# A change to a kernel

A Trainium2 kernel in raw Bass. Each change is traced through the code before it is run; then its result is given, and at the end why.

## The inputs

From the reference program:

~~~python
kernel_name = 'mk_adj_ffn_d1_adj_r2_36823b'
_drawn_inputs = setup_inputs
def setup_inputs(seed: int=0):
    np.random.seed(seed)
    _w = jnp.asarray
    def _rec_inputs():
        import jax
        import jax.numpy as jnp
        _gk = jax.random.key(seed)
        x = -0.0002928 + 1 * jax.random.normal(jax.random.fold_in(_gk, 1), (128, 64, 128), jnp.float32)
        _a = jax.random.bernoulli(jax.random.fold_in(_gk, 2), 0.125, (64, 64))
        _a = jnp.logical_or(_a, jnp.swapaxes(_a, -1, -2))
        _a = jnp.logical_or(_a, jnp.eye(64, dtype=bool))
        adj = _a.astype(jnp.int32)
        return (x, adj)
    x, adj = _rec_inputs()
    def _L0_gnn_setup():
        import jax, jax.numpy as jnp
        import numpy as np
        ALPHA = 0.2
        NEG_INF = -1000000000000.0
        key = jax.random.key(seed)
        k1, k2, k3, k4, k5 = jax.random.split(key, 5)
        B, N, C_in, C_out = (8, 1024, 128, 128)
        inp = jax.random.normal(k1, (B, N, C_in), dtype=jnp.float32)
        adj = jax.random.randint(k2, (N, N), 0, 2, dtype=jnp.int32)
        limit = 1.414 * np.sqrt(6.0 / (C_in + C_out))
        W1 = jax.random.uniform(k3, (C_in, C_out), jnp.float32, -limit, limit)
        W2 = jax.random.uniform(k4, (C_in, C_out), jnp.float32, -limit, limit)
        W3 = jax.random.uniform(k5, (C_in, C_out), jnp.float32, -limit, limit)
        return {'inp': inp, 'adj': adj, 'W1': W1, 'W2': W2, 'W3': W3}
    _L0_gnn_all = _L0_gnn_setup()
    _L0_gnn_in = {k: v for k, v in _L0_gnn_all.items() if k in ('W1', 'W2', 'W3')}
    del _L0_gnn_all
    def _L0_ffn_setup():
        import jax, jax.numpy as jnp
        import numpy as np
        N_EXPERTS = 8
        TOP_K = 2
        key = jax.random.key(seed)
        ks = jax.random.split(key, 5)
        B, T, C, E, H = (8, 1024, 128, 8, 341)
        scale = 1.0 / np.sqrt(C)
        return {'x': jax.random.normal(ks[0], (B, T, C), dtype=jnp.float32), 'router_w': jax.random.normal(ks[1], (E, C), dtype=jnp.float32) * scale, 'w1': jax.random.normal(ks[2], (E, H, C), dtype=jnp.float32) * scale, 'w2': jax.random.normal(ks[3], (E, C, H), dtype=jnp.float32) * (1.0 / np.sqrt(H)), 'w3': jax.random.normal(ks[4], (E, H, C), dtype=jnp.float32) * scale}
    _L0_ffn_all = _L0_ffn_setup()
    _L0_ffn_in = {k: v for k, v in _L0_ffn_all.items() if k in ('router_w', 'w1', 'w2', 'w3')}
    del _L0_ffn_all
    return {'x': x, 'adj': adj, 'L0_gnn_W1': _L0_gnn_in['W1'], 'L0_gnn_W2': _L0_gnn_in['W2'], 'L0_gnn_W3': _L0_gnn_in['W3'], 'L0_ffn_router_w': _L0_ffn_in['router_w'], 'L0_ffn_w1': _L0_ffn_in['w1'], 'L0_ffn_w2': _L0_ffn_in['w2'], 'L0_ffn_w3': _L0_ffn_in['w3']}
def setup_inputs(seed=0):
    import zlib
    import numpy as np
    out = dict(_drawn_inputs(seed))
    spreads = {}
    factors = {}
    for name, (base, spread) in spreads.items():
        noise = np.random.default_rng([zlib.crc32(name.encode()), seed]).standard_normal(out[name].shape)
        drawn = base * np.exp(spread * noise) if base else spread * noise
        out[name] = jnp.asarray(drawn.astype(out[name].dtype))
    for name, factor in factors.items():
        out[name] = (out[name] * factor).astype(out[name].dtype)
    return out
~~~

## The kernel

This version passes the check below.

~~~python
from contextlib import ExitStack
import concourse.bass as bass
from concourse import mybir
BATCH, N, C = 128, 64, 128
E, H = 8, 341
P = 128
T = BATCH * N
BT = 512
NB = T // BT
TI = BT // P
FULL = H // P
REST = H - FULL * P
PURE = E * FULL
MIXED = -(-E * REST // P)
CH = PURE + MIXED
LAG = 4
ALPHA, NEG, EPS, TOP_EPS = 0.2, 1e12, 1e-5, 1e-9
TINY = 2.0 ** -126
SEGMENTS = []
for _k in range(MIXED):
    _p = 0
    while _p < P:
        _e = min((_k * P + _p) // REST, E - 1)
        _end = P if _e == E - 1 else min(P, (_e + 1) * REST - _k * P)
        SEGMENTS.append((_k, _p, _end, _e))
        _p = _end
SOON = 2
LATE_DMAS = 1 + len(SEGMENTS)
IDLE = range(29, 34)
HEAD = 18
def kernel_body(nc, x, adj, gnn_w1T, gnn_w2T, gnn_w3, routerT, w1T, w3T, w2, outT):
    fp32, fp32r, i32 = mybir.dt.float32, mybir.dt.float32r, mybir.dt.int32
    ALU, ACT, X = mybir.AluOpType, mybir.ActivationFunctionType, mybir.AxisListType.X
    PE, DVE, SCA, POOL, SP = nc.tensor, nc.vector, nc.scalar, nc.gpsimd, nc.sync
    x_blocks = x.rearrange("(b t p) c -> p b t c", t=TI, p=P)
    gate_rows = [nc.dram_tensor(f"gate_rows{i}", (E, BT), fp32).ap() for i in range(2)]
    with ExitStack() as ctx:
        def sb(name, shape, dt=fp32):
            return ctx.enter_context(nc.sbuf_tensor(name, shape, dt))
        def pair(name, shape, dt=fp32, n=2):
            return [sb(f"{name}{i}", shape, dt) for i in range(n)]
        def bank(name):
            return ctx.enter_context(nc.psum_tensor(name, [P, BT], fp32))
        def sem(name):
            return ctx.enter_context(nc.semaphore(name))
        ident = sb("ident", [P, P])
        adj_sb = sb("adj_sb", [P, N], i32)
        mask = sb("mask", [P, TI, N])
        no_edge = sb("no_edge", [P, TI, N])
        tie = sb("tie", [P, TI, E, E])
        minus_half, eps = sb("minus_half", [P, TI]), sb("eps", [P, TI])
        g1T, g2T, g3 = sb("g1T", [P, C]), sb("g2T", [P, C]), sb("g3", [P, C])
        scores_w = sb("scores_w", [P, C])
        rw = sb("rw", [P, P])
        rw_hi, rw_lo = sb("rw_hi", [P, P], fp32r), sb("rw_lo", [P, P], fp32r)
        w1_hi, w1_lo = sb("w1_hi", [P, CH, P], fp32r), sb("w1_lo", [P, CH, P], fp32r)
        w3_hi, w3_lo = sb("w3_hi", [P, CH, P], fp32r), sb("w3_lo", [P, CH, P], fp32r)
        w2_hi, w2_lo = sb("w2_hi", [P, CH, P], fp32r), sb("w2_lo", [P, CH, P], fp32r)
        gate = pair("gate", [P, E + MIXED, BT])
        w1_in = gate[1][:, 0:6, :].rearrange("p a b -> p (a b)")[:, 0:CH * P].rearrange("p (c k) -> p c k", k=P)
        w3_in = gate[1][:, 6:12, :].rearrange("p a b -> p (a b)")[:, 0:CH * P].rearrange("p (c k) -> p c k", k=P)
        w2_in = gate[0][:, E:E + 6, :].rearrange("p a b -> p (a b)")[:, 0:CH * P].rearrange("p (c k) -> p c k", k=P)
        x_in = pair("x_in", [P, TI, C])
        stats = sb("stats", [P, TI, 6])
        apart, squares = sb("apart", [P, TI]), sb("squares", [P, TI])
        mean, var_eps, rstd = sb("mean", [P, TI]), sb("var_eps", [P, TI]), sb("rstd", [P, TI])
        xn = sb("xn", [P, TI, C])
        xnT = sb("xnT", [P, BT])
        qT = sb("qT", [P, BT])
        v = sb("v", [P, TI, C])
        small_e = sb("small_e", [P, TI, N])
        scores = sb("scores", [P, TI, N])
        row_max = sb("row_max", [P, TI])
        probs = sb("probs", [P, TI, P])
        row_sum = sb("row_sum", [P, TI])
        row_scale = sb("row_scale", [P, TI])
        probsT = sb("probsT", [P, TI, P])
        att = sb("att", [P, TI, C])
        x2 = pair("x2", [P, TI, C])
        mean2, var_eps2, rstd2 = sb("mean2", [P, TI]), sb("var_eps2", [P, TI]), sb("rstd2", [P, TI])
        xn2 = sb("xn2", [P, TI, C])
        xT_hi, xT_lo = pair("xT_hi", [P, BT], fp32r), pair("xT_lo", [P, BT], fp32r)
        logitsT = sb("logitsT", [P, BT])
        logits = sb("logits", [P, TI, E])
        top = sb("top", [P, TI])
        shifted = sb("shifted", [P, TI, E])
        expo = sb("expo", [P, TI, E])
        total = sb("total", [P, TI])
        prob = sb("prob", [P, TI, E])
        above = sb("above", [P, TI, E, E])
        rank = sb("rank", [P, TI, E])
        gates = sb("gates", [P, TI, E])
        gatesT = sb("gatesT", [TI * E, P])
        act = pair("act", [P, BT])
        gated = pair("gated", [P, BT])
        hid = pair("hid", [P, BT], n=4)
        hid_hi, hid_lo = pair("hid_hi", [P, BT], fp32r, 4), pair("hid_lo", [P, BT], fp32r, 4)
        y_out = sb("y_out", [P, BT])
        h1_ps, h3_ps = [bank("h1_ps0"), bank("h1_ps1")], [bank("h3_ps0"), bank("h3_ps1")]
        y_ps = bank("y_ps")
        A, B, D = bank("att_ps0"), bank("att_ps1"), bank("router_ps")
        gnn_in, adj_in, x_arrived = sem("gnn_in"), sem("adj_in"), sem("x_arrived")
        w1_arrived, w3_arrived, w2_arrived = sem("w1_arrived"), sem("w3_arrived"), sem("w2_arrived")
        pool_step, ident_set, consts_set, masks_set = (sem(n) for n in ("pool_step", "ident_set", "consts_set", "masks_set"))
        wprod_ps, wprod_set, edges_set = sem("wprod_ps"), sem("wprod_set"), sem("edges_set")
        hi_split, lo_split_dve, lo_split_pool = sem("hi_split"), sem("lo_split_dve"), sem("lo_split_pool")
        att_step = sem("att_step")
        moments_set, rstd_set, xn_set, xT_ps, xT_set = (sem(n) for n in ("moments_set", "rstd_set", "xn_set", "xT_ps", "xT_set"))
        q_ps, q_set, v_ps, v_set, e_ps = (sem(n) for n in ("q_ps", "q_set", "v_ps", "v_set", "e_ps"))
        small_set, leaky_set, kept_set, masked_set, shifted_set = (sem(n) for n in ("small_set", "leaky_set", "kept_set", "masked_set", "shifted_set"))
        probs_set, scale_set, pT_ps, pT_set, pv_ps = (sem(n) for n in ("probs_set", "scale_set", "pT_ps", "pT_set", "pv_ps"))
        att_set, x2_set = sem("att_set"), sem("x2_set")
        router_step = sem("router_step")
        moments2_set, rstd2_set, xn2_set, x2T_ps, xhi_set = (sem(n) for n in ("moments2_set", "rstd2_set", "xn2_set", "x2T_ps", "xhi_set"))
        xlo_set, lgT_ps, lgT_set, lg_ps, lg_shifted = (sem(n) for n in ("xlo_set", "lgT_ps", "lgT_set", "lg_ps", "lg_shifted"))
        lg_exp, gates_set, gT_ps, gT_set = (sem(n) for n in ("lg_exp", "gates_set", "gT_ps", "gT_set"))
        rows_written, gate_soon, gate_late = sem("rows_written"), sem("gate_soon"), sem("gate_late")
        h1_done, h3_done, act_set, gated_set = (sem(n) for n in ("h1_done", "h3_done", "act_set", "gated_set"))
        hid_set, hhi_set, hlo_set, w2_done = (sem(n) for n in ("hid_set", "hhi_set", "hlo_set", "w2_done"))
        y_set, out_stored = sem("y_set"), sem("out_stored")
        graphs = [slice(0, N), slice(N, P)]
        def own_scores(at):
            return B[at, :].rearrange("p (t m) -> p t m", t=TI)[:, :, at]
        block = ctx.enter_context(nc.Block())
        def wait(eng, s, count):
            if not isinstance(count, int) or count > 0:
                eng.wait_ge(s, count)
        def over_blocks(eng, start, prepare, multiply, finish=None):
            def turn(b, par, chunks=True, next_block=True, block_after=True):
                for c in range(CH):
                    if chunks:
                        multiply(b, par, c)
                    if next_block:
                        prepare(b + 1, 1 - par, CH + c)
                    if block_after:
                        prepare(b + 2, par, c)
                    if chunks and finish:
                        finish(b, par, c)
            start()
            steps = [k for k in range(2 * CH) if k not in IDLE]
            for i, k in enumerate(steps):
                prepare(0, 0, k)
                if 0 <= i - HEAD < CH:
                    prepare(1, 1, i - HEAD)
            for k in range(len(steps) - HEAD, CH):
                prepare(1, 1, k)
            turn(0, 0)
            with eng.Fori(0, (NB - 4) // 2) as i:
                turn(i * 2 + 1, 1)
                turn(i * 2 + 2, 0)
            turn(NB - 3, 1)
            turn(NB - 2, 0, block_after=False)
            turn(NB - 1, 1, next_block=False, block_after=False)
        @block.sync
        def _(sp):
            def load_x(n, par):
                wait(sp, moments_set, n)
                sp.dma_start(x_in[par][:], x_blocks[:, n] if isinstance(n, int) else
                             x_blocks[:, bass.ds(n, 1)].rearrange("p b t c -> p (b t) c")).then_inc(x_arrived, 16)
            def load_gates(n, par):
                sp.wait_ge(gT_set, n + 1)
                sp.dma_start(gate_rows[par].rearrange("e (t p) -> t e p", t=TI), gatesT[:]).then_inc(rows_written, 16)
                sp.wait_ge(rows_written, n * 16 + 16)
                if isinstance(n, int) and n == 0:
                    sp.wait_ge(lo_split_dve, 3)
                    sp.wait_ge(lo_split_pool, 1)
                for e0, e1, signal in ((0, SOON, gate_soon), (SOON, E, gate_late)):
                    sp.dma_start(gate[par][:, e0:e1, :].rearrange("p e t -> p (e t)"),
                                 gate_rows[par][e0:e1].rearrange("e t -> (e t)").partition_broadcast(P)).then_inc(signal, 16)
                for k, p0, p1, e in SEGMENTS:
                    sp.dma_start(gate[par][p0:p1, E + k, :],
                                 gate_rows[par][e].partition_broadcast(p1 - p0)).then_inc(gate_late, 16)
            def store_out(n):
                sp.wait_ge(y_set, n + 1)
                sp.dma_start(outT[:, bass.ds(n * BT, BT)], y_out[:]).then_inc(out_stored, 16)
            def start():
                load_x(0, 0)
                sp.dma_start(g1T[:], gnn_w1T).then_inc(gnn_in, 16)
                sp.dma_start(g2T[:], gnn_w2T).then_inc(gnn_in, 16)
                sp.dma_start(g3[:], gnn_w3).then_inc(gnn_in, 16)
                sp.dma_start(rw[:], routerT).then_inc(gnn_in, 16)
                sp.dma_start(adj_sb[0:N, :], adj).then_inc(adj_in, 16)
                sp.dma_start(adj_sb[N:P, :], adj).then_inc(adj_in, 16)
                sp.dma_start(w1_in, w1T.rearrange("c (k h) -> c k h", h=P)).then_inc(w1_arrived, 16)
                sp.dma_start(w3_in, w3T.rearrange("c (k h) -> c k h", h=P)).then_inc(w3_arrived, 16)
                sp.dma_start(w2_in, w2.rearrange("(k h) c -> h k c", h=P)).then_inc(w2_arrived, 16)
                load_x(1, 1)
                load_x(2, 0)
                load_gates(0, 0)
            def turn(b, par, load=True, gates=True):
                if load:
                    load_x(b + 3, 1 - par)
                if not isinstance(b, int) or b > 0:
                    store_out(b - 1)
                if gates:
                    load_gates(b + 1, 1 - par)
            start()
            turn(0, 0)
            with sp.Fori(0, (NB - 4) // 2) as i:
                turn(i * 2 + 1, 1)
                turn(i * 2 + 2, 0)
            turn(NB - 3, 1, load=False)
            turn(NB - 2, 0, load=False)
            turn(NB - 1, 1, load=False, gates=False)
            store_out(NB - 1)
            sp.wait_ge(out_stored, NB * 16)
        @block.tensor
        def _(pe):
            def split_product(out, hi_w, lo_w, hi_x, lo_x, start=True, stop=True):
                PE.matmul(out, hi_w, hi_x, start=start, stop=False, skip_group_check=True)
                PE.matmul(out, hi_w, lo_x, start=False, stop=False, skip_group_check=True)
                return PE.matmul(out, lo_w, hi_x, start=False, stop=stop, skip_group_check=True)
            def prepare(n, par, k):
                if k == 5:
                    pe.wait_ge(xn_set, n + 1)
                    wait(pe, pT_set, n)
                    for t in range(TI):
                        last = PE.transpose(A[:, t * P:(t + 1) * P], xn[:, t, :], ident[:])
                    last.then_inc(xT_ps, 1)
                if k == 7:
                    pe.wait_ge(xT_set, n + 1)
                    wait(pe, att_set, n)
                    PE.matmul(B[:], scores_w[:], xnT[:], start=True, stop=True).then_inc(q_ps, 1)
                if k == 8:
                    for t in range(TI):
                        last = PE.matmul(A[:, t * P:(t + 1) * P], xnT[:, t * P:(t + 1) * P], g3[:],
                                         start=True, stop=True, skip_group_check=True)
                    last.then_inc(v_ps, 1)
                if k == 9:
                    pe.wait_ge(q_set, n + 1)
                    for t in range(TI):
                        at = slice(t * P, (t + 1) * P)
                        last = PE.matmul(B[:, at], qT[:, at], xnT[:, at], start=True, stop=True,
                                         skip_group_check=True)
                    last.then_inc(e_ps, 1)
                if k == 14:
                    pe.wait_ge(probs_set, n + 1)
                    pe.wait_ge(v_set, n + 1)
                    for t in range(TI):
                        last = PE.transpose(A[:, t * P:(t + 1) * P], probs[:, t, :], ident[:])
                    last.then_inc(pT_ps, 1)
                if k == 15:
                    pe.wait_ge(pT_set, n + 1)
                    for t in range(TI):
                        last = PE.matmul(B[:, t * P:(t + 1) * P], probsT[:, t, :], v[:, t, :],
                                         start=True, stop=True, skip_group_check=True)
                    last.then_inc(pv_ps, 1)
                if k == 23:
                    pe.wait_ge(xn2_set, n + 1)
                    wait(pe, gT_set, n)
                    for t in range(TI):
                        last = PE.transpose(D[:, t * P:(t + 1) * P], xn2[:, t, :], ident[:])
                    last.then_inc(x2T_ps, 1)
                if k == 25:
                    pe.wait_ge(xlo_set, n + 1)
                    if isinstance(n, int) and n == 0:
                        pe.wait_ge(lo_split_dve, 1)
                    split_product(D[:], rw_hi[:], rw_lo[:], xT_hi[par][:], xT_lo[par][:]).then_inc(lgT_ps, 1)
                if k == 27:
                    pe.wait_ge(lgT_set, n + 1)
                    for t in range(TI):
                        last = PE.transpose(D[:, t * P:(t + 1) * P], logitsT[:, t * P:(t + 1) * P], ident[:])
                    last.then_inc(lg_ps, 1)
                if k == 39:
                    pe.wait_ge(gates_set, n + 1)
                    PE.transpose(D[0:TI * E, 0:P], gates[:].rearrange("p t e -> p (t e)"),
                                 ident[:]).then_inc(gT_ps, 1)
            def start():
                pe.wait_ge(gnn_in, 64)
                PE.matmul(B[:, 0:C], g1T[:], g2T[:], start=True, stop=True).then_inc(wprod_ps, 1)
                pe.wait_ge(ident_set, 1)
                pe.wait_ge(wprod_set, 1)
            def multiply(b, par, c):
                g, i = b * CH + c, par * CH + c
                if c == 0:
                    pe.wait_ge(xlo_set, b + 1)
                    if isinstance(b, int) and b == 0:
                        pe.wait_ge(lo_split_dve, 3)
                wait(pe, act_set, g - 1)
                split_product(h1_ps[i % 2][:], w1_hi[:, c, :], w1_lo[:, c, :],
                              xT_hi[par][:], xT_lo[par][:]).then_inc(h1_done, 1)
                wait(pe, gated_set, g - 1)
                split_product(h3_ps[i % 2][:], w3_hi[:, c, :], w3_lo[:, c, :],
                              xT_hi[par][:], xT_lo[par][:]).then_inc(h3_done, 1)
                if c >= LAG:
                    pe.wait_ge(hlo_set, g - LAG + 1)
                    if c == LAG:
                        if isinstance(b, int) and b == 0:
                            pe.wait_ge(lo_split_pool, 1)
                        wait(pe, y_set, b)
                    split_product(y_ps[:], w2_hi[:, c - LAG, :], w2_lo[:, c - LAG, :],
                                  hid_hi[(i - LAG) % 4][:], hid_lo[(i - LAG) % 4][:],
                                  start=(c == LAG), stop=False).then_inc(w2_done, 1)
                    if c == LAG:
                        for t in range(TI):
                            PE.matmul(y_ps[:, t * P:(t + 1) * P], x2[par][:, t, :], ident[:],
                                      start=False, stop=False, skip_group_check=True)
                elif not isinstance(b, int) or b > 0:
                    tail_product(b, par, c)
            def tail_product(b, par, c):
                g, i = b * CH + c - LAG, (par * CH + c - LAG) % 4
                k = CH - LAG + c
                pe.wait_ge(hlo_set, g + 1)
                split_product(y_ps[:], w2_hi[:, k, :], w2_lo[:, k, :], hid_hi[i][:], hid_lo[i][:],
                              start=False, stop=(k == CH - 1)).then_inc(w2_done, 1)
            over_blocks(pe, start, prepare, multiply)
            for c in range(LAG):
                tail_product(NB, 0, c)
        @block.scalar
        def _(sc):
            def prepare(n, par, k):
                if k == 5:
                    sc.wait_ge(xT_ps, n + 1)
                    SCA.activation(xnT[:], A[:], ACT.Copy).then_inc(xT_set, 1)
                if k == 7:
                    sc.wait_ge(q_ps, n + 1)
                    SCA.activation(qT[:], B[:], ACT.Copy).then_inc(q_set, 1)
                if k == 9:
                    sc.wait_ge(e_ps, n + 1)
                    for at in graphs:
                        last = SCA.activation(small_e[at, :, :], own_scores(at), ACT.Copy, scale=ALPHA)
                    last.then_inc(small_set, 1)
                if k == 10:
                    sc.wait_ge(v_ps, n + 1)
                    SCA.activation(v[:].rearrange("p t c -> p (t c)"), A[:], ACT.Copy).then_inc(v_set, 1)
                if k == 12:
                    sc.wait_ge(shifted_set, n + 1)
                    for at in graphs:
                        last = SCA.activation(probs[at, :, at], scores[at, :, :], ACT.Exp)
                    last.then_inc(probs_set, 1)
                if k == 14:
                    sc.wait_ge(pT_ps, n + 1)
                    SCA.activation(probsT[:].rearrange("p t m -> p (t m)"), A[:], ACT.Copy).then_inc(pT_set, 1)
                if k == 16:
                    sc.wait_ge(pv_ps, n + 1)
                    sc.wait_ge(scale_set, n + 1)
                    for t in range(TI):
                        last = SCA.activation(att[:, t, :], B[:, t * P:(t + 1) * P], ACT.Relu,
                                              scale=row_scale[:, t:t + 1])
                    last.then_inc(att_set, 1)
                if k == 23:
                    sc.wait_ge(x2T_ps, n + 1)
                    wait(sc, h3_done, (n - 1) * CH)
                    SCA.activation(xT_hi[par][:], D[:], ACT.Copy).then_inc(xhi_set, 1)
                if k == 25:
                    sc.wait_ge(lgT_ps, n + 1)
                    SCA.activation(logitsT[:], D[:], ACT.Copy).then_inc(lgT_set, 1)
                if k == 34:
                    sc.wait_ge(lg_shifted, n + 1)
                    SCA.activation(expo[:].rearrange("p t e -> p (t e)"),
                                   shifted[:].rearrange("p t e -> p (t e)"), ACT.Exp).then_inc(lg_exp, 1)
                if k == 40:
                    sc.wait_ge(gT_ps, n + 1)
                    wait(sc, rows_written, n * 16)
                    SCA.activation(gatesT[:], D[0:TI * E, 0:P], ACT.Copy).then_inc(gT_set, 1)
                if isinstance(n, int) and n == 0 and k in WEIGHTS_AT:
                    w_in, hi, arrived = WEIGHTS_AT[k]
                    sc.wait_ge(arrived, 16)
                    SCA.activation(hi[:], w_in, ACT.Copy).then_inc(hi_split, 1)
            EXPONENTIALS_AT = 12
            WEIGHTS_AT = {7: (w1_in, w1_hi, w1_arrived), 14: (w3_in, w3_hi, w3_arrived),
                          16: (w2_in, w2_hi, w2_arrived)}
            def coarse(g, i):
                sc.wait_ge(hid_set, g + 1)
                wait(sc, w2_done, g - 3)
                SCA.activation(hid_hi[i % 4][:], hid[i % 4][:], ACT.Copy).then_inc(hhi_set, 1)
            def start():
                sc.wait_ge(wprod_ps, 1)
                SCA.activation(scores_w[:], B[:, 0:C], ACT.Copy).then_inc(wprod_set, 1)
                SCA.activation(rw_hi[:], rw[:], ACT.Copy).then_inc(hi_split, 1)
            def multiply(b, par, c):
                g, i = b * CH + c, par * CH + c
                if c == LAG and (not isinstance(b, int) or b > 0):
                    result(b - 1)
                sc.wait_ge(h1_done, g + 1)
                wait(sc, hid_set, g - 1)
                SCA.activation(act[i % 2][:], h1_ps[i % 2][:], ACT.Silu).then_inc(act_set, 1)
                if c != EXPONENTIALS_AT and (not isinstance(g, int) or g > 0):
                    coarse(g - 1, i - 1)
            def finish(b, par, c):
                if c == EXPONENTIALS_AT:
                    coarse(b * CH + c - 1, par * CH + c - 1)
            def result(n):
                sc.wait_ge(w2_done, n * CH + CH)
                wait(sc, out_stored, n * 16)
                SCA.activation(y_out[:], y_ps[:], ACT.Copy).then_inc(y_set, 1)
            over_blocks(sc, start, prepare, multiply, finish)
            coarse(NB * CH - 1, 2 * CH - 1)
            result(NB - 1)
        @block.vector
        def _(dve):
            ATT_STEPS, ROUTER_STEPS = 6, 16
            def att(instruction, n, j):
                instruction.then_inc(att_step, 1)
                dve.wait_ge(att_step, n * ATT_STEPS + j)
            def router(instruction, n, j):
                instruction.then_inc(router_step, 1)
                dve.wait_ge(router_step, n * ROUTER_STEPS + j)
            def even_odd(source):
                for t in range(TI):
                    last = DVE.bn_stats(stats[:, t, :], source[:, t, :])
                return last
            def moments(mean, var_eps, step, n):
                DVE.tensor_tensor(mean[:], stats[:, :, 1], stats[:, :, 4], ALU.add)
                DVE.tensor_tensor(apart[:], stats[:, :, 1], stats[:, :, 4], ALU.subtract)
                step(DVE.tensor_tensor(squares[:], stats[:, :, 2], stats[:, :, 5], ALU.add), n, 2)
                DVE.tensor_scalar(mean[:], mean[:], 0.5, None, ALU.mult)
                step(DVE.tensor_tensor(apart[:], apart[:], apart[:], ALU.mult), n, 3)
                step(DVE.scalar_tensor_tensor(squares[:], apart[:], C / 4, squares[:], ALU.mult, ALU.add), n, 4)
                return DVE.tensor_scalar(var_eps[:], squares[:], 1 / C, EPS, ALU.mult, ALU.add)
            def normalise(out, source, mean, rstd, tiles):
                for t in tiles:
                    last = DVE.tensor_scalar(out[:, t, :], source[:, t, :], mean[:, t:t + 1],
                                             rstd[:, t:t + 1], ALU.subtract, ALU.mult)
                return last
            def per_token(a, m):
                return a[:].unsqueeze(2).broadcast_to([P, TI, m])
            def prepare(n, par, k):
                if k == 1:
                    dve.wait_ge(x_arrived, n * 16 + 16)
                    even_odd(x_in[par]).then_inc(att_step, 1)
                if k == 2:
                    dve.wait_ge(att_step, n * ATT_STEPS + 1)
                    moments(mean, var_eps, att, n).then_inc(moments_set, 1)
                if k == 3:
                    dve.wait_ge(rstd_set, n + 1)
                    wait(dve, xT_ps, n)
                    normalise(xn, x_in[par], mean, rstd, (0, 1))
                if k == 4:
                    normalise(xn, x_in[par], mean, rstd, (2, 3)).then_inc(xn_set, 1)
                    if isinstance(n, int) and n == 0:
                        constants()
                if k == 9:
                    dve.wait_ge(small_set, n + 1)
                    for at in graphs:
                        last = DVE.tensor_tensor(scores[at, :, :], own_scores(at), small_e[at, :, :], ALU.max)
                    last.then_inc(leaky_set, 1)
                if k == 11:
                    dve.wait_ge(masked_set, n + 1)
                    att(DVE.reduce_max(row_max[:], scores[:], axis=X), n, 5)
                    DVE.tensor_tensor(scores[:], scores[:], per_token(row_max, N), ALU.subtract).then_inc(shifted_set, 1)
                if k == 13:
                    dve.wait_ge(probs_set, n + 1)
                    att(DVE.reduce_sum(row_sum[:], probs[:], axis=X), n, 6)
                    DVE.reciprocal(row_scale[:], row_sum[:]).then_inc(scale_set, 1)
                if k == 18:
                    dve.wait_ge(x2_set, n + 1)
                    even_odd(x2[par]).then_inc(router_step, 1)
                if k == 19:
                    dve.wait_ge(router_step, n * ROUTER_STEPS + 1)
                    moments(mean2, var_eps2, router, n).then_inc(moments2_set, 1)
                if k == 20:
                    dve.wait_ge(rstd2_set, n + 1)
                    wait(dve, x2T_ps, n)
                    normalise(xn2, x2[par], mean2, rstd2, (0, 1))
                if k == 21:
                    normalise(xn2, x2[par], mean2, rstd2, (2, 3)).then_inc(xn2_set, 1)
                if k == 23:
                    dve.wait_ge(xhi_set, n + 1)
                    DVE.tensor_tensor(xT_lo[par][:], D[:], xT_hi[par][:].bitcast(fp32),
                                      ALU.subtract).then_inc(xlo_set, 1)
                if k == 28:
                    dve.wait_ge(lg_ps, n + 1)
                    router(DVE.tensor_copy(logits[:], D[:].rearrange("p (t e) -> p t e", t=TI)[:, :, 0:E]), n, 5)
                    router(DVE.reduce_max(top[:], logits[:], axis=X), n, 6)
                    DVE.tensor_tensor(shifted[:], logits[:], per_token(top, E), ALU.subtract).then_inc(lg_shifted, 1)
                if k == 35:
                    dve.wait_ge(lg_exp, n + 1)
                    router(DVE.reduce_sum(total[:], expo[:], axis=X), n, 7)
                    router(DVE.reciprocal(top[:], total[:]), n, 8)
                    router(DVE.tensor_tensor(prob[:], expo[:], per_token(top, E), ALU.mult), n, 9)
                this = prob[:].unsqueeze(3).broadcast_to([P, TI, E, E])
                other = prob[:].unsqueeze(2).broadcast_to([P, TI, E, E])
                if k == 36:
                    router(DVE.tensor_tensor(above[:], other, this, ALU.subtract), n, 10)
                    DVE.tensor_tensor(above[:], above[:], tie[:], ALU.is_gt).then_inc(router_step, 1)
                if k == 37:
                    dve.wait_ge(router_step, n * ROUTER_STEPS + 11)
                    router(DVE.reduce_sum(rank[:], above[:], axis=X), n, 12)
                    router(DVE.scalar_tensor_tensor(gates[:], rank[:], 1.5, prob[:], ALU.is_lt, ALU.mult), n, 13)
                if k == 38:
                    router(DVE.reduce_sum(total[:], gates[:], axis=X), n, 14)
                    router(DVE.tensor_scalar_add(total[:], total[:], TOP_EPS), n, 15)
                    router(DVE.reciprocal(top[:], total[:]), n, 16)
                    DVE.tensor_tensor(gates[:], gates[:], per_token(top, E), ALU.mult).then_inc(gates_set, 1)
                if isinstance(n, int) and n == 0 and k in (11, 15):
                    w_in, hi, lo, count = {11: (w1_in, w1_hi, w1_lo, 2), 15: (w3_in, w3_hi, w3_lo, 3)}[k]
                    dve.wait_ge(hi_split, count)
                    DVE.tensor_tensor(lo[:], w_in, hi[:].bitcast(fp32), ALU.subtract).then_inc(lo_split_dve, 1)
            def fine(g, i):
                dve.wait_ge(hhi_set, g + 1)
                DVE.tensor_tensor(hid_lo[i % 4][:], hid[i % 4][:], hid_hi[i % 4][:].bitcast(fp32),
                                  ALU.subtract).then_inc(hlo_set, 1)
            def start():
                pass
            def constants():
                dve.wait_ge(adj_in, 32)
                DVE.tensor_scalar(mask[:], adj_sb[:].unsqueeze(1).broadcast_to([P, TI, N]), 0.0, None,
                                  ALU.is_gt).then_inc(edges_set, 1)
                dve.wait_ge(edges_set, 1)
                DVE.tensor_scalar(no_edge[:], mask[:], -1.0, NEG, ALU.add, ALU.mult)
                DVE.memset(probs[:], 0.0).then_inc(masks_set, 1)
                dve.wait_ge(hi_split, 1)
                DVE.tensor_tensor(rw_lo[:], rw[:], rw_hi[:].bitcast(fp32), ALU.subtract).then_inc(lo_split_dve, 1)
                dve.wait_ge(consts_set, 1)
            def multiply(b, par, c):
                g, i = b * CH + c, par * CH + c
                weight = c // FULL if c < PURE else E + c - PURE
                if c == 0:
                    dve.wait_ge(gate_soon, b * 16 + 16)
                if c == SOON * FULL:
                    dve.wait_ge(gate_late, (b + 1) * (16 * LATE_DMAS))
                dve.wait_ge(h3_done, g + 1)
                wait(dve, hid_set, g - 1)
                DVE.tensor_tensor(gated[i % 2][:], h3_ps[i % 2][:], gate[par][:, weight, :],
                                  ALU.mult).then_inc(gated_set, 1)
                if not isinstance(g, int) or g > 1:
                    fine(g - 2, i - 2)
            over_blocks(dve, start, prepare, multiply)
            for k in (2, 1):
                fine(NB * CH - k, 2 * CH - k)
        @block.gpsimd
        def _(pool):
            def prepare(n, par, k):
                if k == 2:
                    pool.wait_ge(moments_set, n + 1)
                    POOL.tensor_tensor(rstd[:], var_eps[:], minus_half[:], ALU.pow).then_inc(rstd_set, 1)
                if k == 10:
                    if isinstance(n, int) and n == 0:
                        pool.wait_ge(masks_set, 1)
                    pool.wait_ge(leaky_set, n + 1)
                    POOL.tensor_tensor(scores[:], scores[:], mask[:], ALU.mult).then_inc(kept_set, 1)
                    pool.wait_ge(kept_set, n + 1)
                    POOL.tensor_tensor(scores[:], scores[:], no_edge[:], ALU.add).then_inc(masked_set, 1)
                if k == 17:
                    pool.wait_ge(att_set, n + 1)
                    wait(pool, w2_done, (n - 2) * CH + 2 if not isinstance(n, int) or n >= 2 else 0)
                    POOL.tensor_tensor(x2[par][:], x_in[par][:], att[:], ALU.add).then_inc(x2_set, 1)
                if k == 19:
                    pool.wait_ge(moments2_set, n + 1)
                    POOL.tensor_tensor(rstd2[:], var_eps2[:], minus_half[:], ALU.pow).then_inc(rstd2_set, 1)
                if isinstance(n, int) and n == 0 and k == 19:
                    pool.wait_ge(hi_split, 4)
                    POOL.tensor_tensor(w2_lo[:], w2_in, w2_hi[:].bitcast(fp32), ALU.subtract).then_inc(lo_split_pool, 1)
            def start():
                POOL.memset(ident[:], 0.0).then_inc(pool_step, 1)
                pool.wait_ge(pool_step, 1)
                POOL.affine_select(out=ident[:], in_=ident[:], compare_op=ALU.not_equal, fill=1.0, base=0,
                                   pattern=[[-1, P]], channel_multiplier=1).then_inc(ident_set, 1)
                POOL.memset(tie[:], -TINY).then_inc(pool_step, 1)
                pool.wait_ge(pool_step, 2)
                POOL.affine_select(out=tie[:], in_=tie[:], compare_op=ALU.is_gt, fill=0.0, base=0,
                                   pattern=[[0, TI], [1, E], [-1, E]], channel_multiplier=0).then_inc(consts_set, 1)
                POOL.memset(minus_half[:], -0.5).then_inc(pool_step, 1)
                pool.wait_ge(pool_step, 3)
            def multiply(b, par, c):
                g, i = b * CH + c, par * CH + c
                pool.wait_ge(act_set, g + 1)
                pool.wait_ge(gated_set, g + 1)
                wait(pool, hlo_set, g - 3)
                POOL.tensor_tensor(hid[i % 4][:], act[i % 2][:], gated[i % 2][:], ALU.mult).then_inc(hid_set, 1)
            over_blocks(pool, start, prepare, multiply)
def hidden_order():
    whole = [e * H + k for e in range(E) for k in range(FULL * P)]
    rest = [e * H + FULL * P + k for e in range(E) for k in range(REST)]
    return whole + rest
def kernel(x, adj, L0_gnn_W1, L0_gnn_W2, L0_gnn_W3, L0_ffn_router_w, L0_ffn_w1, L0_ffn_w2, L0_ffn_w3):
    import numpy as np
    import concourse.bacc as bacc
    from concourse.bass_utils import run_bass_kernel_spmd
    def a(v):
        return np.asarray(v)
    order = hidden_order()
    pad = CH * P - len(order)
    router = np.pad(a(L0_ffn_router_w).T, ((0, 0), (0, P - E)))
    w1T = np.pad(a(L0_ffn_w1).reshape(E * H, C)[order].T, ((0, 0), (0, pad)))
    w3T = np.pad(a(L0_ffn_w3).reshape(E * H, C)[order].T, ((0, 0), (0, pad)))
    w2 = np.pad(a(L0_ffn_w2).transpose(0, 2, 1).reshape(E * H, C)[order], ((0, pad), (0, 0)))
    given = {
        "x_dram": a(x).reshape(T, C), "adj_dram": a(adj), "gnn_w1T_dram": a(L0_gnn_W1).T,
        "gnn_w2T_dram": a(L0_gnn_W2).T, "gnn_w3_dram": a(L0_gnn_W3), "router_dram": router,
        "w1T_dram": w1T, "w3T_dram": w3T, "w2_dram": w2,
    }
    given = {k: np.ascontiguousarray(v) for k, v in given.items()}
    nc = bacc.Bacc("TRN2", target_bir_lowering=False, num_devices=1)
    args = [nc.dram_tensor(k, v.shape, mybir.dt.from_np(v.dtype), kind="ExternalInput").ap()
            for k, v in given.items()]
    args.append(nc.dram_tensor("outT_dram", (C, T), mybir.dt.float32, kind="ExternalOutput").ap())
    kernel_body(nc, *args)
    got = run_bass_kernel_spmd(nc, [given], core_ids=[0]).results[0]["outT_dram"]
    return np.ascontiguousarray(got.T).reshape(BATCH, N, C)
~~~

## The check

Each version is built for the chip and then run in the instruction-level simulator with its race detector on. The run must end, and the outputs must be finite and agree with the reference within bounds. A version can fail by a data race, a semaphore race, a deadlock, NaN or inf, wrong values, a read of memory that it has not written, or a refusal by the build. The simulator fills memory that was never written with NaN and refuses most reads of bytes that still belong to an earlier tile.

## Change 1, to the kernel above

~~~diff
--- before.py
+++ after.py
@@ -27,7 +27,8 @@
 SOON = 2
 LATE_DMAS = 1 + len(SEGMENTS)
 IDLE = range(29, 34)
-HEAD = 18
+HEAD = 20
+EARLY = (18, 20)
 def kernel_body(nc, x, adj, gnn_w1T, gnn_w2T, gnn_w3, routerT, w1T, w3T, w2, outT):
     fp32, fp32r, i32 = mybir.dt.float32, mybir.dt.float32r, mybir.dt.int32
     ALU, ACT, X = mybir.AluOpType, mybir.ActivationFunctionType, mybir.AxisListType.X
@@ -126,25 +127,28 @@
             if not isinstance(count, int) or count > 0:
                 eng.wait_ge(s, count)
         def over_blocks(eng, start, prepare, multiply, finish=None):
-            def turn(b, par, chunks=True, next_block=True, block_after=True):
+            def turn(b, par, begun=0, next_block=True, block_after=True):
                 for c in range(CH):
-                    if chunks:
+                    if c >= begun:
                         multiply(b, par, c)
                     if next_block:
                         prepare(b + 1, 1 - par, CH + c)
                     if block_after:
                         prepare(b + 2, par, c)
-                    if chunks and finish:
+                    if finish:
                         finish(b, par, c)
-            start()
+            if start:
+                start()
             steps = [k for k in range(2 * CH) if k not in IDLE]
             for i, k in enumerate(steps):
                 prepare(0, 0, k)
                 if 0 <= i - HEAD < CH:
                     prepare(1, 1, i - HEAD)
             for k in range(len(steps) - HEAD, CH):
+                if k in EARLY:
+                    multiply(0, 0, EARLY.index(k))
                 prepare(1, 1, k)
-            turn(0, 0)
+            turn(0, 0, begun=len(EARLY))
             with eng.Fori(0, (NB - 4) // 2) as i:
                 turn(i * 2 + 1, 1)
                 turn(i * 2 + 2, 0)
@@ -491,8 +495,6 @@
                 dve.wait_ge(hhi_set, g + 1)
                 DVE.tensor_tensor(hid_lo[i % 4][:], hid[i % 4][:], hid_hi[i % 4][:].bitcast(fp32),
                                   ALU.subtract).then_inc(hlo_set, 1)
-            def start():
-                pass
             def constants():
                 dve.wait_ge(adj_in, 32)
                 DVE.tensor_scalar(mask[:], adj_sb[:].unsqueeze(1).broadcast_to([P, TI, N]), 0.0, None,
@@ -516,7 +518,7 @@
                                   ALU.mult).then_inc(gated_set, 1)
                 if not isinstance(g, int) or g > 1:
                     fine(g - 2, i - 2)
-            over_blocks(dve, start, prepare, multiply)
+            over_blocks(dve, None, prepare, multiply)
             for k in (2, 1):
                 fine(NB * CH - k, 2 * CH - k)
         @block.gpsimd
@@ -539,7 +541,7 @@
                 if k == 19:
                     pool.wait_ge(moments2_set, n + 1)
                     POOL.tensor_tensor(rstd2[:], var_eps2[:], minus_half[:], ALU.pow).then_inc(rstd2_set, 1)
-                if isinstance(n, int) and n == 0 and k == 19:
+                if isinstance(n, int) and n == 1 and k == 2:
                     pool.wait_ge(hi_split, 4)
                     POOL.tensor_tensor(w2_lo[:], w2_in, w2_hi[:].bitcast(fp32), ALU.subtract).then_inc(lo_split_pool, 1)
             def start():
~~~

### Trace

1. The diff, hunk by hunk.
 - Constants: `HEAD` goes from 18 to 20, and `EARLY = (18, 20)` is new. They set the interleaving of `prepare(0, ...)` and `prepare(1, ...)` on PE, ACT, DVE and Pool.
 - `turn`: `chunks` becomes `begun`, so `multiply` runs only for `c >= begun`; `finish` loses its `chunks` guard; `start` may be None.
 - Prologue tail: `multiply(0, 0, EARLY.index(k))` runs where `k in EARLY`, then `turn(0, 0, begun=len(EARLY))`. This touches `h1_ps`, `h3_ps`, `act`, `gated`, `hid` and the semaphores `h1_done`, `h3_done`, `act_set`, `gated_set`, `hid_set`.
 - DVE: the empty `start` is removed and None is passed.
 - Pool: the split into `w2_lo` moves from (n=0, k=19) to (n=1, k=2). It touches `w2_in` (inside `gate[0]`), `w2_hi`, `hi_split` and `lo_split_pool`.

2. Numbers. H=341, so FULL=2, REST=85, PURE=16. E*REST=680, MIXED=6, CH=22. `steps` holds 0..43 without 29..33, that is 0..28 and 34..43, which is 39 entries, with i from 0 to 38.

3. HEAD=20, first loop. `if 0 <= i - HEAD < CH` is first true at i=20, giving `prepare(1, 1, 0)`. At i=22 it gives `prepare(1, 1, 2)` after `prepare(0, 0, 22)`. At the last trip, i=38, it gives `prepare(1, 1, 18)` after `prepare(0, 0, 43)`. So k=0..18 of block 1 are used up here.

4. Tail loop: `for k in range(len(steps) - HEAD, CH)` is range(19, 22), with k = 19, 20, 21. Is each member of EARLY met?
 - k=19: not in EARLY, so only `prepare(1, 1, 19)`.
 - k=20: in EARLY, index 1, so `multiply(0, 0, 1)` and then `prepare(1, 1, 20)`.
 - k=21: only `prepare(1, 1, 21)`.
 - k=18 is never a value of this loop, so `multiply(0, 0, 0)` is not issued here.

 The remaining chance is `turn(0, 0, begun=2)`, where `if c >= begun` skips c=0 and c=1. Chunk 0 of block 0 is therefore multiplied on no engine, while chunk 1 is.

5. What do the semaphores do with a missing chunk? Counts in `multiply` use g = b*CH + c, so chunk 1 has g=1.
 - PE, `multiply(0, 0, 1)`: `wait(pe, act_set, g - 1)` has count 0 and is not emitted; likewise `gated_set`. It writes `h1_ps[1]` and `h3_ps[1]` and increments, giving h1_done = 1 and h3_done = 1.
 - ACT, `multiply(0, 0, 1)`: `sc.wait_ge(h1_done, g + 1)` asks for 2. The value is 1.
 - DVE, `multiply(0, 0, 1)`: `dve.wait_ge(h3_done, g + 1)` asks for 2. The value is 1.
 - Pool: `pool.wait_ge(act_set, g + 1)` asks for 2. The value is 0, since ACT has not passed.

6. Can PE supply the second increment without the other engines? After `multiply(0, 0, 1)`, PE has nothing at k=20 or 21 of block 1. In `turn(0, 0)` at c=0, `prepare(1, 1, 22)` and `prepare(2, 0, 0)` are empty on PE. At c=1, `prepare(1, 1, 23)` has `pe.wait_ge(xn2_set, n + 1)`, asking for 2. That increment comes from DVE `k == 21` with n=1, which DVE issues after its `multiply(0, 0, 1)`. DVE is held there for h3_done 2. The cycle is PE on `xn2_set`, DVE on `h3_done`, PE again. Even past it, chunk 2 has `wait(pe, act_set, g - 1)` asking for 1, which ACT cannot give. No other line increments `h1_done` or `h3_done`, so the hang occurs on every schedule.

7. Does something stop the run before that point? First, the earlier waits with the new HEAD. Block 1 up to k=19 follows block 0 in the same order on all four engines. Block 1's k=7 on PE waits `att_set` 1, set at block 0's k=16. `stats` is rewritten at i=21 by DVE, after DVE's own block 0 moments at k=19, where the `router` step on `squares` waits for the last read of `stats`. These close.

8. SP's `load_x(2, 0)` overwrites `x_in[0]` once `moments_set` is 2, at DVE's i=22. Before it, DVE's k=18 of block 0 held `dve.wait_ge(x2_set, n + 1)`, so Pool's last read of `x_in[0]` has ended, and DVE's own normalising at k=3 and k=4 lies earlier. No overlap there.

9. The moved split on Pool: `pool.wait_ge(hi_split, 4)` still precedes it. The fourth `hi_split` comes from ACT at n=0, k=16, which waits for `w2_arrived` and does not depend on Pool's split. SP's `load_gates(0, 0)` writes over `w2_in` only after `sp.wait_ge(lo_split_pool, 1)`. The `moments_set` 2 that Pool waits for just before comes from DVE's block 1 k=2; its `x_in[1]` load sits in SP's queue before `load_gates`. No cycle here.

10. Early reads by PE in chunk 1. The c == 0 waits on `xlo_set` and `lo_split_dve` 3 disappear with chunk 0. PE already has `xlo_set` 1 from k=25 and `gates_set` 1 from k=39. The DVE splits at k=11 and k=15 come before that gates instruction on DVE's queue, which the Trainium skill's VectorE page describes as starting the next instruction only once the pipeline empties, with exceptions. PE's wait on `gates_set` thus follows the splits by many instructions, each with a wait of its own. A race report here is unlikely. DVE's lost `gate_soon` wait does no harm yet, because DVE never passes `h3_done` to read `gate[0]`.

11. The unguarded `finish` acts only at c=12, and every later `turn` has begun=0; nothing new follows. The None start is guarded by `if start`.

12. Weighing. The certain fault is the skipped chunk 0: the tail loop begins at 19, so EARLY's 18 is never met. ACT waits for h1_done 2, DVE for h3_done 2, Pool for act_set 2 and PE for xn2_set 2, with both done counters at 1. This precedes any output, so neither wrong values nor NaN can reach the comparison. The only rival is a race report on the weight splits, which their queue order makes unlikely. The forecast is a deadlock in the prologue.

Verdict before the run: it deadlocks (chance of passing: 2 in 100).

### Result

The version deadlocked.

~~~text
DeadlockException: Deadlock detected!
simulate(): machine quiescent with 9 timeline(s) still parked — deadlock:
  Core 0: PE waits for DVE, DVE waits for PE.
  The program has branches, so an instruction said to be still to come may never run.
  Core 0: PE is stuck at I-324 (EventSemaphore, just before kernel.py:256): xn2_set (Sem142) is 1 and must be >= 2. DVE I-3524 (TensorScalarPtr, kernel.py:417) would add 1, but comes 5 instructions after I-3518, where DVE is stuck; 4 more instructions would add to it.
  Core 0: DVE is stuck at I-3518 (TensorTensor, kernel.py:517): h3_done (Sem158) is 1 and must be >= 2. PE I-336 (Matmult, kernel.py:216) would add 1, but comes 10 instructions after I-324, where PE is stuck; 129 more instructions would add to it.
  Core 0: ACT is stuck at I-2302 (Activation, kernel.py:381): h1_done (Sem157) is 1 and must be >= 2. PE I-332 (Matmult, kernel.py:216) would add 1, but comes 7 instructions after I-324, where PE is stuck; 129 more instructions would add to it.
  Core 0: SP is stuck at I-87 (DMACopy, kernel.py:162): moments_set (Sem117) is 2 and must be >= 3. DVE I-3547 (TensorScalarPtr, kernel.py:414) would add 1, but comes 20 instructions after I-3518, where DVE is stuck; 3 more instructions would add to it.
  Core 0: PL is stuck at I-4819 (EventSemaphore, just before kernel.py:563): act_set (Sem159) 
~~~

## Trying a fix

Steps 4 and 5 found this. `EARLY = (18, 20)` names 18, but the tail begins at 19, so chunk 0 is skipped: h3_done and h1_done stay at 1, DVE and ACT need 2, and PE waits at xn2_set 1. Both entries must lie in 19 to 21; moving them keeps `HEAD = 20`.

~~~diff
--- before.py
+++ after.py
@@ -29,5 +29,5 @@
 IDLE = range(29, 34)
 HEAD = 20
-EARLY = (18, 20)
+EARLY = (19, 21)
 def kernel_body(nc, x, adj, gnn_w1T, gnn_w2T, gnn_w3, routerT, w1T, w3T, w2, outT):
     fp32, fp32r, i32 = mybir.dt.float32, mybir.dt.float32r, mybir.dt.int32
~~~

The tail now issues chunk 0 at 19 and chunk 1 at 21 on all four engines, so both done counters reach 2 and the c == 0 waits return. The new risk is DVE's wait for `gate_soon` 16 inside the prologue. SP needs gT_set 1, lo_split_dve 3 and lo_split_pool 1 for it, and all come from instructions queued before the tail. No cycle is visible; a hidden race remains a small risk. Chance of passing: 92 in 100.

The patched version passed the check.

The run confirms that chunks 0 and 1 placed at 19 and 21 end the deadlock; the patched version was not run on a chip. It cures the fault, adds no wait to the source and gives up no part of the change. "Both entries must lie in 19 to 21" holds only at `HEAD = 20`: since `len(steps) - HEAD` sets the tail, `HEAD = 21` would have it begin at 18 and meet the old entries.

## Why change 1 failed

Work skipped in one loop has to be issued in another, because the waits between the engines in `multiply` take their counts from `g = b * CH + c`, which starts at the first chunk. The rule comes from the code: a wait whose increment stands behind a waiter of the same cycle never ends. Before the change, `turn(0, 0)` issued all 22 chunks of block 0 itself, so no list had to match a range. The same waits would hang a chip (not run).

The trace in hindsight. The forecast of the deadlock was right. Step 4 decided it by listing the tail's values; steps 5 and 6 gave the counts and the cycle.

Step 10 is false where it says "many instructions, each with a wait of its own". The four `DVE.tensor_scalar` calls of `normalise` have no waits between them, nor do the first instructions in `moments`. The Trainium skill's VectorE page also warns that the pipeline drain does not make a same-engine read-after-write safe, but here the weight splits are read by PE, behind its wait on `gates_set`, whose increment is on a later DVE compute instruction. The run raised no race on these reads, and both done counters at 1 show that PE had made them. The patched version issues `multiply(0, 0, 0)`, and with it `pe.wait_ge(lo_split_dve, 3)`, before PE's first read of `w1_lo` and `w3_lo`.

To carry over. When a software-pipelined prologue moves named iterations into a leftover loop and skips them in the main one, write out that loop's range and check that every named index falls in it, because absolute semaphore counts turn one skipped chunk into a hang.
